# A change to a kernel

A Trainium2 kernel in raw Bass. Each change is traced through the code before it is run; then its result is given, and at the end why.

## The inputs

The reference program's inputs, by name, type and shape:

~~~text
x: float32 [6250, 64]
src: int32 [200000]
dst: int32 [200000]
edge_attr_64: float32 [200000, 64]
edge_type_24: int32 [200000]
L0_gnn_W: float32 [128, 256]
L0_gnn_att: float32 [1, 4, 128]
L0_gnn_bias: float32 [64]
L0_gnn_bn_gamma: float32 [4]
L0_gnn_bn_beta: float32 [4]
L2_gnn_W1: float32 [24, 64, 64]
L2_gnn_W2: float32 [24, 64, 64]
L3_gnn_W_self: float32 [64, 64]
L3_gnn_b_self: float32 [64]
L3_gnn_W_self_high: float32 [64, 64]
L3_gnn_b_self_high: float32 [64]
L3_gnn_W_neigh: float32 [64, 64]
L3_gnn_b_neigh: float32 [64]
L3_gnn_W_neigh_high: float32 [64, 64]
L3_gnn_b_neigh_high: float32 [64]
L3_gnn_W_id: float32 [64, 64]
L3_gnn_b_id: float32 [64]
L3_gnn_w_att_low: float32 [1, 64]
L3_gnn_w_att_high: float32 [1, 64]
L3_gnn_w_att_mlp: float32 [1, 64]
L3_gnn_W_att: float32 [3, 3]
~~~

## The kernel

This version passes the check below. Parts that the changes do not touch are left out, as marked.

~~~python
from contextlib import ExitStack
import numpy as np
import concourse.bass as bass
from concourse import mybir
from concourse.alu_op_type import AluOpType as ALU
F32, BF16, I16, I32, U32 = (mybir.dt.float32, mybir.dt.bfloat16, mybir.dt.int16, mybir.dt.int32,
                             mybir.dt.uint32)
ACT = mybir.ActivationFunctionType
AX = mybir.AxisListType
N, E, D, HEADS, RELS = 6250, 200000, 64, 4, 24
P = 128
NB = 50
NBU = 49
G = 8
T = -(-E // (2 * G * P)) * 2 * G
# ... lines 16 to 21 left out
WK = -(-(W + G) // P)
# ... lines 23 to 27 left out
OUTJ, ROW = HEADS * D, 264
SHIFT = 13
LD = 1 << SHIFT
NU = NBU * P
LIST = 32
# ... lines 33 to 36 left out
TWO = range(2)
assert KC * TC == T and TC <= P and NU <= LD and LISTS * LIST == T
class Mem:
    def __init__(self, nc, tag, side="left"):
        self.nc, self.tag, self.side, self.ctx = nc, tag, side, ExitStack()
    def __enter__(self):
        self.ctx.__enter__()
        return self
    def __exit__(self, *a):
        return self.ctx.__exit__(*a)
    def sb(self, name, shape, dt=F32):
        return self.ctx.enter_context(self.nc.sbuf_tensor(f"{self.tag}_{name}", shape, dt, side=self.side))
    def ps(self, name, shape, dt=F32):
        return self.ctx.enter_context(self.nc.psum_tensor(f"{self.tag}_{name}", shape, dt))
class Own:
    def __init__(self, nc, name):
        self.sem, self.n = nc.alloc_semaphore(name), 0
    def of(self, eng):
        self.eng = eng
        return self
# ... lines 57 to 63 left out
    def __enter__(self):
        self.first = self.nc.next_id()
    def __exit__(self, *a):
        if a[0] is None:
            for n in range(self.first, self.nc.next_id()):
                self.free(f"{self.eng.engine.value}_tmp_{n}")
# ... lines 70 to 76 left out
class Loop:
    def __init__(self, nc, eng, trips):
        self.nc, self.eng, self.fori = nc, eng, eng.Fori(0, trips)
    def __enter__(self):
        self.scratch = Scratch(self.nc, self.eng)
        self.scratch.__enter__()
        self.it = self.fori.__enter__()
        return self.it
    def __exit__(self, *a):
        r = self.fori.__exit__(*a)
        self.scratch.__exit__(*a)
        if a[0] is None:
            for reg in self.it.val.handles:
                self.nc.free_register(reg)
        return r
# ... lines 92 to 95 left out
        self.v_done, self.s_done = Own(nc, "vector_done"), Own(nc, "scalar_done")
    def sem(self, name, keep=False):
        self.made += 1
        made = self.nc.alloc_semaphore(f"{name}_{self.made}")
        if not keep:
            self.stage.append(made)
        return made
# ... lines 103 to 106 left out
    def sem_again(self, name):
        if name not in self.empty:
            self.empty[name] = self.sem(name, True)
        return self.empty[name]
def item_values(nc, eng, row, top):
    _, values = nc.values_load_multi_w_load_instructions(
        row[0:1, :], engines=(eng.engine,), min_val=0, max_val=top,
        skip_runtime_bounds_check_because="the item lists are clamped to this range")
# ... lines 115 to 119 left out
def node_view(ap):
    return ap.rearrange("(b p) d -> p b d", p=P)
def by_block(acc):
    return acc[:, :].rearrange("p (b s) -> p b s", s=P)
def make_constants(net, m):
    nc = net.nc
    net.iota_i = m.sb("iota_i", [P, P], I32)
    net.iota = m.sb("iota", [P, P])
    net.iota_b = m.sb("iota_b", [P, P], BF16)
    net.part = m.sb("part", [P, 1])
    net.ident = m.sb("ident", [P, P])
    net.ones = m.sb("ones", [P, P])
# ... lines 132 to 135 left out
        def _(pool):
            pool.iota(net.iota_i[:, :], [[1, P]], base=0, channel_multiplier=0).then_inc(counted, 1)
            pool.iota(part_i[:, :], [[1, 1]], base=0, channel_multiplier=1).then_inc(counted, 1)
        @block.vector
        def _(v):
            done = net.v_done.of(v)
            v.wait_ge(counted, 2)
            v.memset(net.ones[:, :], 1.0)
            done(v.tensor_copy(net.iota[:, :], net.iota_i[:, :]))
            v.tensor_copy(net.iota_b[:, :], net.iota_i[:, :])
            done(v.tensor_copy(net.part[:, :], part_i[:, :]))
            done(v.tensor_scalar(net.ident[:, :], net.iota[:, :], net.part[:, 0:1], None, ALU.is_equal))
class Norm:
    def __init__(self, net, m):
        self.net = net
        self.blocks = m.sb("h", [P, NB + 1, D])
        self.h = self.blocks[:, 0:NB, :]
        self.sq = m.sb("sq", [P, NB, D])
        self.mean, self.var = m.sb("mean", [P, NB]), m.sb("var", [P, NB])
        self.var_made, self.std_made = net.sem_again("norm_var_made"), net.sem_again("norm_std_made")
    def vector(self, v, x, done, ready=None):
        h, sq, mean, var = self.h, self.sq, self.mean, self.var
# ... lines 158 to 176 left out
def first_norm(net):
    nc, a = net.nc, net.a
    with Mem(nc, "prep") as t:
        x = t.sb("x", [P, NB, D])
        norm = Norm(net, t)
        x_loaded, h_ready, h_stored = net.sem_again("x_loaded"), net.sem_again("x_ready"), net.sem_again("x_stored")
        with nc.Block() as block:
            @block.sync
            def _(sp):
                sp.dma_start(x[:, :, :], node_view(a["x"])).then_inc(x_loaded, 16)
                sp.wait_ge(h_ready, 1).then_inc(h_ready, -1)
                sp.dma_start(node_view(net.h0_d), norm.h).then_inc(h_stored, 16)
                sp.wait_ge(h_stored, 16).then_inc(h_stored, -16)
            @block.vector
            def _(v):
                v.wait_ge(x_loaded, 16).then_inc(x_loaded, -16)
                norm.vector(v, x, net.v_done.of(v), h_ready)
            @block.scalar
            def _(s):
                norm.scalar(s)
def index_lists(net, e, lists):
    nc, a = net.nc, net.a
    net.start_dst = e.sb("start_dst", [P, NB])
    net.lo_b = lists.sb("lo_b", [P, T], BF16)
    net.hi_b = lists.sb("hi_b", [P, T], BF16)
    by_row = lambda ap: ap.rearrange("(k p e) -> p k e", p=TC, e=P)
    with Mem(nc, "il") as t:
# ... lines 204 to 212 left out
        tp = [t.ps(f"tp{q}", [P, 4, P]) for q in TWO]
        loaded = [net.sem(f"il_loaded{n}") for n in TWO]
        rows_made, counted, summed = net.sem("il_rows_made"), net.sem("il_counted"), net.sem("il_summed")
        turned, copied = net.sem("il_turned"), net.sem("il_copied")
# ... lines 217 to 219 left out
            def _(sp):
                for n, name in enumerate(("src", "dst")):
                    sp.dma_start(raw[n][:, :, :], by_row(a[name][0:EP])).then_inc(loaded[n], 16)
            @block.tensor
            def _(pe):
                pe.wait_ge(rows_made, 1)
                for i, (k0, some) in enumerate(chunks):
                    if i >= 2:
                        pe.wait_ge(copied, i - 1)
                    for k in range(some):
                        ins = pe.transpose(tp[i % 2][:, k, 0:TC], flt[:, k0 + k, :], net.ident[0:TC, 0:TC])
                    ins.then_inc(turned, 1)
                pe.wait_ge(counted, 1)
                pe.matmul(tiles[:, :], net.ones[0:TC, :], count[:, :], start=True, stop=True).then_inc(summed, 1)
# ... lines 234 to 255 left out
def histogram_src(net, m):
    nc = net.nc
    GH = 16
    with Mem(nc, "hi") as t:
# ... lines 260 to 264 left out
        counts = t.sb("counts", [P, NBU])
# ... lines 266 to 269 left out
        zeroed, counted, summed, scanned = (net.sem(f"hist_{n}") for n in
# ... lines 271 to 317 left out
        self.net, self.span, self.wk = net, span, wk
# ... lines 319 to 328 left out
        net, span = self.net, self.span
# ... lines 330 to 361 left out
        self.tag, self.wide, self.broadcast = tag, wk * P, broadcast
        self.flat = net.nc.dram_tensor(f"{tag}_flat", [self.wide], dt).ap()
        self.row = m.sb(tag, [P if broadcast else 1, self.wide], dt)
        self.stored, self.loaded = net.sem_again("row_stored"), net.sem_again("row_loaded")
# ... lines 366 to 371 left out
def dst_items(net, m, e):
    nc, a = net.nc, net.a
    net.grel = m.sb("grel", [P, WL], U32)
    net.dloc = m.sb("dloc", [P, WL])
    net.row_u = e.sb("row_u", [P, WL], U32)
    net.ends = e.sb("ends", [P, WL, 2])
    net.lo_b = e.sb("item_lo_b", [P, WL], BF16)
    net.hi_b = e.sb("item_hi_b", [P, WL], BF16)
    rows_dst = Rows(net, m, "row_dst", WK, I32, False)
    net.row_dst = rows_dst.row
    net.row_item = e.sb("row_item", [1, 2, WL], I32)
    item_flat = nc.dram_tensor("row_item_flat", [WL * 2], I32).ap()
    by_item = lambda flat: flat.rearrange("(k p e) -> p k e", p=P, e=P)
    with Mem(nc, "di") as t:
        items = Items(net, t, "item", 1, WK)
        raw = [t.sb(f"raw_{name}", [P, WK, P], I32) for name in ("src", "dst", "rel")]
        src, dst, rel, loc, near, row = (t.sb(x, [P, WK, P]) for x in ("src", "dst", "rel", "loc", "near", "row"))
        row_i = t.sb("row_i", [P, WK, P], I32)
        low, loc_b = t.sb("low", [P, WK, P], BF16), t.sb("loc_b", [P, WK, P], BF16)
# ... lines 391 to 393 left out
        blocks = t.sb("blocks", [P, WK], I32)
        digit = t.sb("digit", [P, WL], I32)
        tp = [t.ps(f"tp{q}", [P, 4, P]) for q in TWO]
# ... lines 397 to 400 left out
        turnable, turned, taken = net.sem("di_turnable"), net.sem("di_turned"), net.sem("di_taken")
# ... lines 402 to 405 left out
            def _(pool):
                items.pool(pool)
                pool.wait_ge(listed, 1)
                for k in range(WK):
                    for r, name in zip(raw, ("src", "dst", "rel")):
                        pool.indirect_dma_start(
                            out=r[:, k, :], out_offset=None,
                            in_=a[name][0:EP].rearrange("(t e) -> t e", e=P),
                            in_offset=bass.IndirectOffsetOnAxis(ap=items.tile_u[:, k:k + 1], axis=0)
                        ).then_inc(raw_gathered, 16)
# ... lines 416 to 433 left out
            def _(pe):
                n = 0
                for i, values in enumerate((loc, row, dst, rel)):
                    pe.wait_ge(turnable, i + 1)
                    for k0, some in chunks:
                        if n >= 2:
                            pe.wait_ge(taken, n - 1)
                        for k in range(some):
                            ins = pe.transpose(tp[n % 2][:, k, :], values[:, k0 + k, :], net.ident[:, :])
                        ins.then_inc(turned, 1)
                        n += 1
# ... lines 445 to 492 left out
    net.row_bsrc, net.row_tsrc, net.bsrc = rows_b.row, rows_t.row, rows_f.row
# ... lines 494 to 496 left out
        def _(pool):
            items.pool(pool)
        @block.vector
        def _(v):
            done = net.v_done.of(v)
            items.vector(v, net.start_src, done)
            v.tensor_copy(both[:, 0, :], items.b128[:, :])
            v.tensor_copy(both[:, 1, :], items.tile_u[:, :]).then_inc(listed, 1)
        @block.sync
        def _(sp):
            sp.wait_ge(listed, 1)
            rows_b.sync(net, sp, both[:, 0, :])
            rows_t.sync(net, sp, both[:, 1, :])
            rows_f.sync(net, sp, items.b128[:, :])
            sp.wait_ge(rows_f.loaded, 48).then_inc(rows_f.loaded, -48)
def node_products(net, e):
    nc, a = net.nc, net.a
    net.products = e.sb("products", [P, NBU, OUTJ])
    with Mem(nc, "np") as t:
        h = t.sb("h", [P, NBU, D])
        wn = t.sb("wn", [D, OUTJ])
        ht = t.sb("ht", [D, NBU * P])
        tp = [t.ps(f"tp{q}", [D, 4, P]) for q in TWO]
        ps = [t.ps(f"ps{q}", [P, 2, OUTJ]) for q in TWO]
        loaded, turned, copied, done, taken = (net.sem("np_" + x) for x in ("loaded", "turned", "copied", "done", "taken"))
# ... lines 522 to 525 left out
            def _(sp):
                sp.dma_start(h[:, :, :], node_view(net.h0_d[0:NU, :])).then_inc(loaded, 16)
                sp.dma_start(wn[:, :], a["W"][0:D, :]).then_inc(loaded, 16)
# ... lines 529 to 546 left out
            def _(s):
                for i, (b0, some) in enumerate(lots):
                    s.wait_ge(turned, i + 1)
                    s.copy(ht[:, b0 * P:(b0 + some) * P], tp[i % 2][:, 0:some, :].rearrange("d k e -> d (k e)")
                           ).then_inc(copied, 1)
            @block.vector
            def _(v):
                for i, (b0, some) in enumerate(pairs):
                    v.wait_ge(done, i + 1)
                    v.tensor_copy(net.products[:, b0:b0 + some, :], ps[i % 2][:, 0:some, :]).then_inc(taken, 1)
def edge_pass(net, e):
    nc, a = net.nc, net.a
    GP = G * P
    HALF = G // 2
# ... lines 561 to 565 left out
    before = e.sb("before", [P, P])
# ... lines 567 to 585 left out
    products = net.products[:, :, :].rearrange("p b f -> p (b f)")
# ... lines 587 to 589 left out
    tp = e.ps("tp", [P, HALF, P])
    z = [e.ps(f"z{p}", [P, 2, WIDE]) for p in TWO]
    at = e.ps("at", [P, 512])
# ... lines 593 to 600 left out
    sem = lambda name, keep=False: net.sem("edge_" + name, keep)
    weights_loaded, spare_made = sem("weights_loaded"), sem("spare_made")
# ... lines 603 to 609 left out
    turned, feats_ready = sem("turned"), sem("feats_ready")
    z_ready, z_free = sem("z_ready"), sem("z_free")
    exp_made, soft_ready, half_cleared = (sem(x) for x in ("exp_made", "soft_ready", "half_cleared"))
    moved, saved, at_ready, at_free = sem("moved"), sem("saved"), sem("at_ready"), sem("at_free")
# ... lines 614 to 616 left out
        sem(x) for x in ("out_i_made", "out_j_made", "ranked", "multiplied", "dotted", "picked", "based"))
    with nc.Block() as block:
# ... lines 619 to 680 left out
        def _(s):
# ... lines 682 to 690 left out
            def turn(q):
                pairs = feats[q][0:D, :].rearrange("p (i t e) -> p i t e", t=2, e=P)
                s.wait_ge(turned, 1).then_inc(turned, -1)
                for t in TWO:
                    ins = s.copy(pairs[:, :, t, :], tp[t * D:(t + 1) * D, :, :])
                ins.then_inc(feats_ready, 1)
# ... lines 697 to 727 left out
        def _(pe):
            def turn(q, landed):
                pe.wait_ge(gathered[q], landed)
                for i in range(HALF):
                    ins = pe.transpose(tp[:, i, :], gath[q][:, i * P:(i + 1) * P], net.ident[:, :])
                ins.then_inc(turned, 1)
# ... lines 734 to 763 left out
            with Loop(nc, pe, GROUPS) as it:
                for q in TWO:
# ... lines 766 to 768 left out
                    blocks = item_values(nc, pe, item[q][0:1, 1, :], (NBU - 1) * OUTJ)
# ... lines 770 to 867 left out
def edge_softmax(net, m):
    nc, a = net.nc, net.a
    view = net.rows_d[0:EP].rearrange("(p c) r -> p c r", c=T)
    with Mem(nc, "sm") as t:
# ... lines 872 to 885 left out
        ps = t.ps("ps", [P, HEADS])
# ... lines 887 to 895 left out
        shifted, raised = net.sem("sm_shifted"), net.sem("sm_raised")
# ... lines 897 to 921 left out
            def _(pool):
                pool.iota(mask_i, [[1, T]], base=0, channel_multiplier=T).then_inc(mask_made, 1)
                pool.wait_ge(counted_ends, 1)
                scatter_counts(net, pool, LISTS_SOFTMAX)
# ... lines 926 to 930 left out
            def _(pe):
                for n, keeps in enumerate((k_d, k_f, k_b, k_f, k_b)):
                    if n == 1:
                        sum_over_edges(pe)
                    pe.wait_ge(ends_made, n + 1)
                    pe.transpose(ps_l[:, 0, :], s2[:, :], net.ident[:, :])
                    pe.transpose(ps_l[:, 1, :], keeps[:, :], net.ident[:, :]).then_inc(ends_turned, 1)
                    pe.wait_ge(carry_made, n + 1)
                    pe.transpose(ps[:, :], carry[:, :], net.ident[0:HEADS, 0:HEADS]).then_inc(carry_turned, 1)
# ... lines 940 to 1054 left out
def add_items(net, v, acc, blk, added, sums, cols):
    nc = net.nc
    blocks = item_values(nc, v, blk, NBU * P)
# ... lines 1058 to 1094 left out
def attention_sum(net, acc):
# ... lines 1096 to 1099 left out
    with Mem(nc, "at") as t:
# ... lines 1101 to 1109 left out
        ps = [t.ps(f"ps{q}", [P, GS, P]) for q in TWO]
        sem = lambda name: net.sem("at_" + name)
        loaded = [sem(f"loaded{r}") for r in range(4)]
        weighted, placed, squared, onehot, messaged, summed, added = (
# ... lines 1114 to 1162 left out
            def _(pool):
                scatter_counts(net, pool, LISTS_ATTENTION)
# ... lines 1165 to 1214 left out
def dense_sum(net, tag, source, wide, target, add):
    nc = net.nc
    RING = 3
    halves = ((0, 25), (25, NBU))
    most = 25 * P
    with Mem(nc, tag) as t:
        cnt = [t.sb(f"cnt{r}", [P, most]) for r in range(RING)]
        turn = t.sb("turn", [wide, most])
        ps = t.ps("ps", [wide, most])
        tp = t.ps("tp", [P, 512])
        some = 512 // wide
        count_rows = net.count_d[0:NU * LD].rearrange("(b p c) -> b p c", p=P, c=LD)
        sem = lambda name: net.sem_again("dense_" + name)
        loaded = [sem(f"loaded{r}") for r in range(RING)]
        cnt_free, summed, moved, turned, taken = (sem(x) for x in ("cnt_free", "summed", "moved", "turned", "taken"))
        with nc.Block() as block:
            @block.sync
            def _(sp):
                sp.sem_inc(cnt_free, RING)
                n = 0
                for b0, b1 in halves:
                    for b in range(NBU):
                        sp.wait_ge(cnt_free, 1).then_inc(cnt_free, -1)
                        sp.dma_start(cnt[n % RING][:, 0:(b1 - b0) * P], count_rows[b, :, b0 * P:b1 * P]
                                     ).then_inc(loaded[n % RING], 16)
                        n += 1
                sp.wait_ge(cnt_free, RING).then_inc(cnt_free, -RING)
            @block.tensor
            def _(pe):
                n = 0
                for b0, b1 in halves:
                    cols = (b1 - b0) * P
# ... lines 1247 to 1258 left out
                    for i, k0 in enumerate(range(0, b1 - b0, some)):
                        if i:
                            pe.wait_ge(taken, 1).then_inc(taken, -1)
# ... lines 1262 to 1264 left out
                        ins.then_inc(turned, 1)
                    pe.wait_ge(taken, 1).then_inc(taken, -1)
            @block.vector
            def _(v):
                for b0, b1 in halves:
                    cols = (b1 - b0) * P
                    v.wait_ge(summed, 1).then_inc(summed, -1)
                    v.tensor_copy(turn[:, 0:cols], ps[:, 0:cols]).then_inc(moved, 1)
                    for k0 in range(0, b1 - b0, some):
                        k1 = min(k0 + some, b1 - b0)
                        v.wait_ge(turned, 1).then_inc(turned, -1)
                        here = target[:, b0 + k0:b0 + k1, 0:wide]
                        got = tp[:, 0:(k1 - k0) * wide].rearrange("p (k w) -> p k w", w=wide)
                        if add:
                            v.tensor_tensor(here, here, got, ALU.add).then_inc(taken, 1)
                        else:
                            v.tensor_copy(here, got).then_inc(taken, 1)
def gather_sum(net, tag, table, index, acc, cols, ones=False):
    nc = net.nc
    RING = 4
    GROUPS = W // G
    TRIPS, REST = GROUPS // RING, GROUPS % RING
    LIST = RING * G
    wide = cols + (1 if ones else 0)
    with Mem(nc, tag) as t:
        got = [t.sb(f"got{r}", [P, G, wide + wide % 2]) for r in range(RING)]
# ... lines 1291 to 1295 left out
        ps = [t.ps(f"ps{q}", [P, G, P]) for q in TWO]
        sem = lambda name: net.sem_again("gather_" + name)
        gathered, before = net.gathered, list(net.gathered_before)
# ... lines 1299 to 1302 left out
        got_free, onehot, summed, ps_free, added, ones_made = (
            sem(x) for x in ("got_free", "onehot", "summed", "ps_free", "added", "ones_made"))
        placed, squared, oh_free = sem("placed"), sem("squared"), sem("oh_free")
        with nc.Block() as block:
            @block.sync
            def _(sp):
                def lists(w0, i):
                    sp.wait_ge(idx_free, 1).then_inc(idx_free, -1)
                    sp.dma_start(idx[i][:, :], index[:, bass.ds(w0, LIST)]).then_inc(idx_ready[i], 16)
                    sp.wait_ge(blk_free, 1).then_inc(blk_free, -1)
                    sp.dma_start(blk[i][:, :], net.row_dst[:, bass.ds(w0, LIST)]).then_inc(blk_ready[i], 16)
# ... lines 1314 to 1322 left out
            def _(pool):
# ... lines 1324 to 1331 left out
                pool.sem_inc(got_free, RING)
# ... lines 1333 to 1340 left out
                pool.wait_ge(got_free, RING).then_inc(got_free, -RING)
            @block.tensor
            def _(pe):
                def sums(r, landed, list_done):
# ... lines 1345 to 1353 left out
                    ins.then_inc(summed, 1)
# ... lines 1355 to 1363 left out
            def _(s):
                def one_hots(w0, q):
                    s.wait_ge(oh_free, 1).then_inc(oh_free, -1)
                    s.copy(loc[q][:, :], net.dloc[:, bass.ds(w0, G)]).then_inc(placed, 1)
# ... lines 1368 to 1373 left out
                    s.activation(oh[q][:, :, :], far[q][:, :, :], ACT.Relu, bias=1.0, scale=-1.0).then_inc(onehot, 1)
# ... lines 1375 to 1380 left out
            def _(v):
                def add(r, i):
                    q = r % 2
                    v.wait_ge(summed, 1).then_inc(summed, -1)
# ... lines 1385 to 1392 left out
                done(v.memset(acc[:, :], 0.0))
                v.sem_inc(ones_made, 1)
                with Loop(nc, v, TRIPS // 2) as it:
                    for i in TWO:
                        v.wait_ge(blk_ready[i], 16).then_inc(blk_ready[i], -16)
                        for r in range(RING):
# ... lines 1399 to 1404 left out
def after_attention(net, acc, bias, norm):
    nc, a, x = net.nc, net.a, net.x
    loaded = net.sem_again("x_loaded")
    with nc.Block() as block:
        @block.sync
        def _(sp):
            sp.dma_start(x[:, :, :], node_view(a["x"])).then_inc(loaded, 16)
            sp.dma_start(bias[:, :], a["bias"].partition_broadcast(P)).then_inc(loaded, 16)
        @block.gpsimd
        def _(pool):
            scatter_counts(net, pool, LISTS - LISTS_SOFTMAX - LISTS_ATTENTION)
        @block.vector
        def _(v):
            done = net.v_done.of(v)
            v.wait_ge(loaded, 32).then_inc(loaded, -32)
            done(v.scalar_tensor_tensor(x[:, :, :], by_block(acc)[:, :, 0:D], 1.0 / HEADS, x[:, :, :],
                                        ALU.mult, ALU.add))
            done(v.tensor_tensor(x[:, :, :], x[:, :, :], bias[:, None, :].to_broadcast([P, NB, D]), ALU.add))
            norm.vector(v, x, done)
        @block.scalar
        def _(s):
            norm.scalar(s)
def norm_of_x(net, norm):
    with net.nc.Block() as block:
        @block.vector
        def _(v):
            norm.vector(v, net.x, net.v_done.of(v))
        @block.scalar
        def _(s):
            norm.scalar(s)
def degrees(net, acc):
    nc = net.nc
    deg_made, root_made = net.sem("l2_deg_made"), net.sem("l2_root_made")
    with nc.Block() as block:
        @block.vector
        def _(v):
            done = net.v_done.of(v)
            v.tensor_scalar(net.norm[:, :], by_block(acc)[:, :, D], 1.0, None, ALU.max).then_inc(deg_made, 1)
            v.wait_ge(deg_made, 1)
            done(v.reciprocal(net.rdeg[:, :], net.norm[:, :]))
            v.wait_ge(root_made, 1)
            done(v.reciprocal(net.isqrt[:, :], net.root[:, :]))
        @block.scalar
        def _(s):
            s.wait_ge(deg_made, 1)
            s.activation(net.root[:, :], net.norm[:, :], ACT.Sqrt).then_inc(root_made, 1)
def relation_table(net, tag, h, w, table):
    nc = net.nc
    wide = RELS * D
    part = wide // 3
    RING = 4
    lots = [(b0, min(4, NB - b0)) for b0 in range(0, NB, 4)]
    with Mem(nc, tag) as t:
        ws = t.sb("ws", [P, RELS, D])
        ht = t.sb("ht", [P, NB * P])
        out = [t.sb(f"out{r}", [P, wide]) for r in range(RING)]
        tp = [t.ps(f"tp{q}", [D, 4, P]) for q in TWO]
        ps = [t.ps(f"ps{q}", [P, wide]) for q in TWO]
        blocks = table.rearrange("(b p) f -> p b f", p=P)
        sem = lambda name: net.sem_again("table_" + name)
        weights_loaded, cleared = sem("weights_loaded"), sem("cleared")
        turned = [sem(f"turned{q}") for q in TWO]
        tp_free = [sem(f"tp_free{q}") for q in TWO]
        done, done_too, ps_free_s, ps_free_v = (sem(x) for x in ("done", "done_too", "ps_free_s", "ps_free_v"))
        emptied_s, emptied_v = sem("emptied_s"), sem("emptied_v")
        out_free, out_free_too = sem("out_free"), sem("out_free_too")
        stored = [sem(f"stored{r}") for r in range(RING)]
        with nc.Block() as block:
            @block.sync
            def _(sp):
                with nc.allow_non_contiguous_dma("weights by relation, once"):
                    sp.dma_start(ws[0:D, :, :], w.rearrange("r d f -> d r f")).then_inc(weights_loaded, 16)
                sp.sem_inc(out_free, RING)
                sp.sem_inc(out_free_too, RING)
# ... lines 1479 to 1482 left out
                for b in range(NB):
# ... lines 1484 to 1487 left out
                    sp.dma_start(blocks[:, b:b + 1, :], out[b % RING][:, :].unsqueeze(1)).then_inc(stored[b % RING], 16)
                    if b >= 2:
                        sp.wait_ge(stored[(b - 2) % RING], 16).then_inc(stored[(b - 2) % RING], -16)
                        sp.sem_inc(out_free, 1)
                        sp.sem_inc(out_free_too, 1)
                for b in (NB - 2, NB - 1):
                    sp.wait_ge(stored[b % RING], 16).then_inc(stored[b % RING], -16)
                sp.wait_ge(out_free, RING - 2).then_inc(out_free, 2 - RING)
                sp.wait_ge(out_free_too, RING - 2).then_inc(out_free_too, 2 - RING)
# ... lines 1497 to 1499 left out
            def _(pe):
                for i, (b0, some) in enumerate(lots):
                    pe.wait_ge(tp_free[i % 2], 1).then_inc(tp_free[i % 2], -1)
                    for k in range(some):
                        ins = pe.transpose(tp[i % 2][:, k, :], h[:, b0 + k, :], net.ident[:, :])
                    ins.then_inc(turned[i % 2], 1)
                pe.wait_ge(weights_loaded, 16).then_inc(weights_loaded, -16)
# ... lines 1507 to 1509 left out
                for b in range(NB):
                    pe.wait_ge(ps_free_s, 1).then_inc(ps_free_s, -1)
                    pe.wait_ge(ps_free_v, 1).then_inc(ps_free_v, -1)
                    for c in range(3):
                        ins = pe.matmul(ps[b % 2][:, c * 512:(c + 1) * 512], ht[:, b * P:(b + 1) * P],
                                        ws[:, 8 * c:8 * c + 8, :].rearrange("d r f -> d (r f)"), start=True, stop=True)
                    ins.then_inc(done, 1)
            @block.vector
            def _(v):
                v.memset(ws[D:P, :, :], 0.0).then_inc(cleared, 1)
                v.memset(ht[D:P, :], 0.0).then_inc(cleared, 1)
                for i, (b0, some) in enumerate(lots):
                    if i % 2 == 0:
                        v.wait_ge(turned[0], 1).then_inc(turned[0], -1)
                        v.tensor_copy(ht[0:D, b0 * P:(b0 + some) * P],
                                      tp[0][:, 0:some, :].rearrange("d k e -> d (k e)")).then_inc(tp_free[0], 1)
                for b in range(NB):
                    v.wait_ge(done_too, 1).then_inc(done_too, -1)
                    v.wait_ge(out_free_too, 1).then_inc(out_free_too, -1)
                    v.tensor_copy(out[b % RING][:, 2 * part:wide], ps[b % 2][:, 2 * part:wide]).then_inc(emptied_v, 1)
            @block.scalar
            def _(s):
                for i, (b0, some) in enumerate(lots):
                    if i % 2:
                        s.wait_ge(turned[1], 1).then_inc(turned[1], -1)
                        s.copy(ht[0:D, b0 * P:(b0 + some) * P],
                               tp[1][:, 0:some, :].rearrange("d k e -> d (k e)")).then_inc(tp_free[1], 1)
                for b in range(NB):
                    s.wait_ge(done, 1).then_inc(done, -1)
                    s.sem_inc(done_too, 1)
                    s.wait_ge(out_free, 1).then_inc(out_free, -1)
                    s.copy(out[b % RING][:, 0:2 * part], ps[b % 2][:, 0:2 * part]).then_inc(emptied_s, 1)
def relation_mean(net, tag, acc, h, last):
    nc, v = net.nc, net.nc.vector
    with nc.Block() as block:
        @block.vector
        def _(v):
            done = net.v_done.of(v)
            done(v.tensor_tensor(h[:, 0:NB, :], by_block(acc)[:, :, 0:D],
                                 net.rdeg[:, :].unsqueeze(2).to_broadcast([P, NB, D]), ALU.mult))
# ... lines 1550 to 1567 stand in the diff
                for i, name in enumerate(("self", "self_high", "id", "neigh", "neigh_high")):
# ... lines 1569 to 1681 stand in the diff
    dram = lambda name, shape: nc.dram_tensor(name, shape, F32).ap()
    net.src_d = nc.dram_tensor("src_d", [WL * P], I16).ap()
    net.low_d = nc.dram_tensor("low_d", [WL * P], BF16).ap()
    net.loc_d = nc.dram_tensor("loc_d", [WL * P], BF16).ap()
    net.h0_d = dram("h0_d", [NPAD, D])
    net.count_d = dram("count_d", [NU * LD + EP])
    net.rows_d = dram("rows_d", [EP + G * P, ROW])
    net.weight_d = dram("weight_d", [EP, HEADS])
    rel_d = [dram(f"rel{i}_d", [NPAD, RELS * D]) for i in range(2)]
    net.spare_d = dram("spare_d", [2, P, 1])
    with nc.allow_non_contiguous_dma("columns of the edge rows, once"), Mem(nc, "all", "right") as m:
        make_constants(net, m)
        first_norm(net)
        with Mem(nc, "edge") as e:
            net.start_src = e.sb("start_src", [P, NB])
            net.first = e.sb("first", [P, NBU])
            with Mem(nc, "lists") as lists:
                index_lists(net, e, lists)
                histogram_src(net, e)
            dst_items(net, m, e)
            source_items(net, m, e)
# ... lines 1703 to 1711 stand in the diff
        net.retire()
        with Mem(nc, "net") as t:
            net.x = t.sb("x", [P, NB, D])
            acc = t.sb("acc", [P, NB * P])
            bias = t.sb("bias", [P, D])
            net.norm, net.rdeg, net.root, net.isqrt = (t.sb(x, [P, NB]) for x in ("norm", "rdeg", "root", "isqrt"))
            attention_sum(net, acc)
            with Mem(nc, "l1") as n:
# ... lines 1720 to 1725 stand in the diff
                for i in range(2):
                    relation_table(net, f"l2t{i}", norm.blocks, a[f"W{i + 1}"], rel_d[i])
                    gather_sum(net, f"l2s{i}", rel_d[i].rearrange("n (r f) -> (n r) f", f=D), net.grel, acc, D, i == 0)
                    if i == 0:
# ... lines 1730 to 1743 stand in the diff
    return out
def kernel(**inputs):
    from concourse.bass_utils import run_bass_kernel_spmd
    i = {k: np.asarray(v) for k, v in inputs.items()}
    arrays = {
        "x": pad_to(i["x"], NPAD), "src": pad_to(i["src"], EP + G * P, PAD_NODE), "dst": pad_to(i["dst"], EP, PAD_NODE),
        "rel": pad_to(i["edge_type_24"], EP),
        "edge_t": np.ascontiguousarray(pad_to(i["edge_attr_64"], EP + G * P).T),
        "W": i["L0_gnn_W"], "att": i["L0_gnn_att"][0], "bias": i["L0_gnn_bias"],
        "gamma": i["L0_gnn_bn_gamma"], "beta": i["L0_gnn_bn_beta"],
        "W1": i["L2_gnn_W1"], "W2": i["L2_gnn_W2"], "W_att": i["L3_gnn_W_att"],
    }
    for name in ("self", "self_high", "id", "neigh", "neigh_high"):
        arrays["Wt_" + name] = np.ascontiguousarray(i["L3_gnn_W_" + name].T)
        arrays["b_" + name] = i["L3_gnn_b_" + name]
    for name in ("low", "high", "mlp"):
        arrays["att_" + name] = i["L3_gnn_w_att_" + name][0]
    nc = bass.Bass("TRN2", target_bir_lowering=False, num_devices=1)
# ... lines 1762 to 1767 left out
~~~

## The check

Each version is built for the chip and then run in the instruction-level simulator with its race detector on. The run must end, and the outputs must be finite and agree with the reference within bounds. A version can fail by a data race, a semaphore race, a deadlock, NaN or inf, wrong values, a read of memory that it has not written, or a refusal by the build. The simulator fills memory that was never written with NaN and refuses most reads of bytes that still belong to an earlier tile. The race detector takes semaphore waits and drains, with what follows from them, as order. Queue order serves between TensorE's matmuls and transposes, except in the row-tile case below; on another engine it does not order a compute instruction's write after an earlier compute instruction's read, whatever the distance. It also counts as data races, when nothing orders them, two engines on one PSUM bank and 32-partition quadrant, reads included; two matmuls from different row tiles of one tiling mode into one bank and quadrant; and two Pool instructions in which different Q7 cores both read or both write the same 16 partitions, the cores being counted from each operand's start partition. A wait on an engine's compute instruction covers its earlier compute instructions. Most reads of SBUF or PSUM bytes last written under another tensor's name are refused, padding included.

## Change 1, to the kernel above

~~~diff
--- before.py
+++ after.py
@@ -1550,18 +1550,38 @@
             done(v.tensor_scalar(h[:, 0:NB, :], h[:, 0:NB, :], 0.0, None, ALU.max))
             if last:
                 done(v.tensor_tensor(net.x[:, :, :], net.x[:, :, :], h[:, 0:NB, :], ALU.add))
-def channel_tables(net, h, own, table):
+def channel_layer(net, norm, acc, own, table):
     nc, a = net.nc, net.a
+    RING = 3
+    halves = ((0, 25), (25, NB))
+    used = lambda b1: min(b1, NBU)
+    most = 25 * P
+    wide = 2 * D
     with Mem(nc, "ch") as t:
         ws = t.sb("ws", [D + 1, 5 * D])
-        hs = [t.sb(f"hs{q}", [P, D + 1]) for q in TWO]
-        nb = [t.sb(f"nb{q}", [P, 1]) for q in TWO]
         ht = [t.sb(f"ht{q}", [D + 1, P]) for q in TWO]
-        tp = t.ps("tp", [D + 1, P])
-        ps = [t.ps(f"ps{q}", [P, 5 * D]) for q in TWO]
-        sem = lambda name: net.sem(f"ch_{name}")
-        weights_loaded, taken, turned, copied, done, kept, scaled, normed = (
-            sem(x) for x in ("weights_loaded", "taken", "turned", "copied", "done", "kept", "scaled", "normed"))
+        cnt = [t.sb(f"cnt{r}", [P, most]) for r in range(RING)]
+        wa = t.sb("wa", [P, 3, D])
+        w3 = t.sb("w3", [P, 3, 3])
+        lg = t.sb("lg", [P, 25, 3])
+        at = t.sb("at", [P, 25, 3])
+        pr = t.sb("pr", [P, 25, 3])
+        mx = t.sb("mx", [P, 25])
+        turn = norm.sq[:, :, :].rearrange("p b d -> p (b d)")
+        tmp = norm.blocks[:, 0:25, :]
+        ps = t.ps("ps", [P, most])
+        tp = t.ps("tp", [P, 512])
+        product, row = tp[:, 0:5 * D], tp[0:D, 512 - P:512]
+        some = 512 // wide
+        target = by_block(acc)
+        count_rows = net.count_d[0:NU * LD].rearrange("(b p c) -> b p c", p=P, c=LD)
+        sem = lambda name: net.sem("ch_" + name)
+        loaded = [sem(f"loaded{r}") for r in range(RING)]
+        cnt_free, summed, moved, turned, taken = (sem(x) for x in ("cnt_free", "summed", "moved", "turned", "taken"))
+        weights_loaded, mix_loaded, row_turned, copied, done, kept, scaled = (
+            sem(x) for x in ("weights_loaded", "mix_loaded", "row_turned", "copied", "done", "kept", "scaled"))
+        logits, squashed, shifted, raised = (sem(x) for x in ("logits", "squashed", "shifted", "raised"))
+        mixed, stored = sem("mixed"), sem("stored")
         with nc.Block() as block:
             @block.sync
             def _(sp):
@@ -1569,113 +1589,136 @@
                     sp.dma_start(ws[0:D, i * D:(i + 1) * D], a["Wt_" + name]).then_inc(weights_loaded, 16)
                     sp.dma_start(ws[D:D + 1, i * D:(i + 1) * D],
                                  a["b_" + name].rearrange("(a d) -> a d", a=1)).then_inc(weights_loaded, 16)
+                sp.sem_inc(cnt_free, RING)
+                n = 0
+                for b0, b1 in halves:
+                    cols = (used(b1) - b0) * P
+                    for b in range(NBU):
+                        sp.wait_ge(cnt_free, 1).then_inc(cnt_free, -1)
+                        sp.dma_start(cnt[n % RING][:, 0:cols], count_rows[b, :, b0 * P:b0 * P + cols]
+                                     ).then_inc(loaded[n % RING], 16)
+                        n += 1
+                        if n == RING:
+                            for i, name in enumerate(("low", "high", "mlp")):
+                                sp.dma_start(wa[:, i, :], a["att_" + name].partition_broadcast(P)
+                                             ).then_inc(mix_loaded, 16)
+                            sp.dma_start(w3[:, :, :], a["W_att"].partition_broadcast(P)).then_inc(mix_loaded, 16)
+                for b0, b1 in halves:
+                    sp.wait_ge(mixed, 1).then_inc(mixed, -1)
+                    sp.dma_start(node_view(net.out)[:, b0:b1, :], net.x[:, b0:b1, :]).then_inc(stored, 16)
+                sp.wait_ge(stored, 32)
             @block.tensor
             def _(pe):
-                def turn(q):
+                def turn_row(b):
+                    if b:
+                        pe.wait_ge(scaled, 1).then_inc(scaled, -1)
+                    pe.transpose(row, norm.blocks[:, b, :], net.ident[:, :]).then_inc(row_turned, 1)
+                def products(b):
+                    pe.wait_ge(copied, 1).then_inc(copied, -1)
+                    pe.matmul(product, ht[b % 2][:, :], ws[:, :], start=True, stop=True).then_inc(done, 1)
+                pe.wait_ge(weights_loaded, 160)
+                for b in TWO:
+                    turn_row(b)
+                    products(b)
+                n = 0
+                for b0, b1 in halves:
+                    blocks = used(b1) - b0
+                    cols = blocks * P
+                    for b in range(NBU):
+                        pe.wait_ge(loaded[n % RING], 16).then_inc(loaded[n % RING], -16)
+                        for c in range(0, cols, 512):
+                            if c == 3 * 512 and b0 == 0 and b + 2 < NB:
+                                turn_row(b + 2)
+                            ins = pe.matmul(ps[:, c:min(c + 512, cols)], table[:, b, :],
+                                            cnt[n % RING][:, c:min(c + 512, cols)], start=b == 0, stop=b == NBU - 1)
+                        if b < NBU - 1:
+                            ins.then_inc(cnt_free, 1)
+                        else:
+                            ins.then_inc(summed, 1)
+                        if b0 == 0 and b + 2 < NB:
+                            products(b + 2)
+                        n += 1
+                    if b0 == 0:
+                        pe.wait_ge(scaled, 1).then_inc(scaled, -1)
+                    pe.wait_ge(moved, 1).then_inc(moved, -1)
+                    pe.sem_inc(cnt_free, 1)
+                    for i, k0 in enumerate(range(0, blocks, some)):
+                        if i:
+                            pe.wait_ge(taken, 1).then_inc(taken, -1)
+                        for k in range(k0, min(k0 + some, blocks)):
+                            ins = pe.transpose(tp[:, (k - k0) * wide:(k - k0 + 1) * wide],
+                                               turn[:, k * P:(k + 1) * P], net.ident[:, :])
+                        ins.then_inc(turned, 1)
                     pe.wait_ge(taken, 1).then_inc(taken, -1)
-                    pe.transpose(tp[:, :], hs[q][:, :], net.ident[:, :]).then_inc(turned, 1)
-                pe.sem_inc(scaled, 2)
-                pe.wait_ge(weights_loaded, 160)
-                turn(0)
-                with Loop(nc, pe, NB // 2):
-                    for q in TWO:
-                        pe.wait_ge(copied, 1).then_inc(copied, -1)
-                        turn(1 - q)
-                        pe.wait_ge(scaled, 1).then_inc(scaled, -1)
-                        pe.matmul(ps[q][:, :], ht[q][:, :], ws[:, :], start=True, stop=True).then_inc(done, 1)
+            @block.scalar
+            def _(s):
+                for b in range(NB):
+                    s.wait_ge(done, 1).then_inc(done, -1)
+                    s.activation(own[:, b, :], product[:, 0:3 * D], ACT.Relu).then_inc(kept, 1)
+                for _ in halves:
+                    s.wait_ge(logits, 1).then_inc(logits, -1)
+                    s.activation(lg[:, :, :], lg[:, :, :], ACT.Sigmoid).then_inc(squashed, 1)
+                    s.wait_ge(shifted, 1).then_inc(shifted, -1)
+                    s.activation(at[:, :, :], at[:, :, :], ACT.Exp).then_inc(raised, 1)
             @block.vector
             def _(v):
-                def take(b, q):
-                    v.tensor_copy(hs[q][:, 0:D], h[:, bass.ds(b, 1), :].rearrange("p b d -> p (b d)")
-                                  ).then_inc(taken, 1)
-                def copy_turned(q):
-                    v.wait_ge(turned, 1).then_inc(turned, -1)
-                    v.tensor_copy(ht[q][:, :], tp[:, :]).then_inc(copied, 1)
                 own_done = net.v_done.of(v)
-                for q in TWO:
-                    own_done(v.memset(hs[q][:, D:D + 1], 1.0))
-                take(0, 0)
-                copy_turned(0)
-                with Loop(nc, v, NB // 2) as it:
+                def tables():
                     for q in TWO:
-                        b = it * 2 + q
-                        take(b + 1, 1 - q)
-                        v.tensor_copy(nb[q][:, :], net.isqrt[:, bass.ds(b, 1)]).then_inc(normed, 1)
-                        copy_turned(1 - q)
-                        v.wait_ge(normed, 1).then_inc(normed, -1)
+                        own_done(v.memset(ht[q][D:D + 1, :], 1.0))
+                    for b in range(NB):
+                        v.wait_ge(row_turned, 1).then_inc(row_turned, -1)
+                        v.tensor_copy(ht[b % 2][0:D, :], row).then_inc(copied, 1)
                         v.wait_ge(kept, 1).then_inc(kept, -1)
-                        v.tensor_scalar(table[:, bass.ds(b, 1), :].rearrange("p b f -> p (b f)"),
-                                        ps[q][:, 3 * D:5 * D], 0.0, nb[q][:, 0:1], ALU.max,
+                        v.tensor_scalar(table[:, b, :], product[:, 3 * D:5 * D], 0.0, net.isqrt[:, b:b + 1], ALU.max,
                                         ALU.mult).then_inc(scaled, 1)
-            @block.scalar
-            def _(s):
-                with Loop(nc, s, NB // 2) as it:
-                    for q in TWO:
-                        b = it * 2 + q
-                        s.wait_ge(done, 1).then_inc(done, -1)
-                        s.activation(own[:, bass.ds(b, 1), :].rearrange("p b f -> p (b f)"),
-                                     ps[q][:, 0:3 * D], ACT.Relu).then_inc(kept, 1)
-def channel_mix(net, acc, own):
-    nc, a = net.nc, net.a
-    with Mem(nc, "mix") as t:
-        wa = t.sb("wa", [P, 3, D])
-        w3 = t.sb("w3", [P, 3, 3])
-        tmp = t.sb("tmp", [P, NB, D])
-        lg = t.sb("lg", [P, NB, 3])
-        at = t.sb("at", [P, NB, 3])
-        pr = t.sb("pr", [P, NB, 3])
-        mx = t.sb("mx", [P, NB])
-        logits, squashed, shifted, raised = (
-            net.sem(f"mix_{x}") for x in ("logits", "squashed", "shifted", "raised"))
-        loaded, mixed, stored = net.sem_again("x_loaded"), net.sem_again("x_ready"), net.sem_again("x_stored")
-        by_node = lambda x, n: x[:, :].unsqueeze(2).to_broadcast([P, NB, n])
-        with nc.Block() as block:
-            @block.sync
-            def _(sp):
-                for i, name in enumerate(("low", "high", "mlp")):
-                    sp.dma_start(wa[:, i, :], a["att_" + name].partition_broadcast(P)).then_inc(loaded, 16)
-                sp.dma_start(w3[:, :, :], a["W_att"].partition_broadcast(P)).then_inc(loaded, 16)
-                sp.wait_ge(mixed, 1)
-                sp.dma_start(node_view(net.out), net.x[:, :, :]).then_inc(stored, 16)
-                sp.wait_ge(stored, 16)
-            @block.scalar
-            def _(s):
-                s.wait_ge(logits, 1)
-                s.activation(lg[:, :, :], lg[:, :, :], ACT.Sigmoid).then_inc(squashed, 1)
-                s.wait_ge(shifted, 1)
-                s.activation(at[:, :, :], at[:, :, :], ACT.Exp).then_inc(raised, 1)
-            @block.vector
-            def _(v):
-                done = net.v_done.of(v)
-                v.wait_ge(loaded, 64)
-                for i, op in ((0, ALU.add), (1, ALU.subtract)):
-                    o = own[:, :, i * D:(i + 1) * D]
-                    done(v.tensor_tensor(tmp[:, :, :], by_block(acc)[:, :, i * D:(i + 1) * D],
-                                         by_node(net.rdeg, D), ALU.mult))
-                    done(v.tensor_tensor(o, o, tmp[:, :, :], op))
-                for i in range(3):
-                    done(v.tensor_tensor(tmp[:, :, :], own[:, :, i * D:(i + 1) * D],
-                                         wa[:, i:i + 1, :].to_broadcast([P, NB, D]), ALU.mult))
-                    done(v.tensor_reduce(lg[:, :, i], tmp[:, :, :], AX.X, ALU.add))
-                v.sem_inc(logits, 1)
-                v.wait_ge(squashed, 1)
-                for j in range(3):
-                    done(v.tensor_tensor(pr[:, :, :], lg[:, :, :], w3[:, j:j + 1, :].to_broadcast([P, NB, 3]),
-                                         ALU.mult))
-                    done(v.tensor_reduce(at[:, :, j], pr[:, :, :], AX.X, ALU.add))
-                done(v.tensor_scalar(at[:, :, :], at[:, :, :], 1.0 / 3.0, None, ALU.mult))
-                done(v.tensor_reduce(mx[:, :], at[:, :, :], AX.X, ALU.max))
-                v.tensor_tensor(at[:, :, :], at[:, :, :], by_node(mx, 3), ALU.subtract).then_inc(shifted, 1)
-                v.wait_ge(raised, 1)
-                done(v.tensor_reduce(mx[:, :], at[:, :, :], AX.X, ALU.add))
-                done(v.reciprocal(mx[:, :], mx[:, :]))
-                done(v.tensor_scalar(mx[:, :], mx[:, :], 3.0, None, ALU.mult))
-                done(v.tensor_tensor(at[:, :, :], at[:, :, :], by_node(mx, 3), ALU.mult))
-                for i in range(3):
-                    done(v.tensor_tensor(tmp[:, :, :], own[:, :, i * D:(i + 1) * D],
-                                         at[:, :, i:i + 1].to_broadcast([P, NB, D]), ALU.mult))
-                    done(v.tensor_tensor(net.x[:, :, :], net.x[:, :, :], tmp[:, :, :], ALU.add))
-                v.sem_inc(mixed, 1)
+                def sums(b0, b1):
+                    blocks = used(b1) - b0
+                    cols = blocks * P
+                    v.wait_ge(summed, 1).then_inc(summed, -1)
+                    v.tensor_copy(turn[:, 0:cols], ps[:, 0:cols]).then_inc(moved, 1)
+                    for k0 in range(0, blocks, some):
+                        k1 = min(k0 + some, blocks)
+                        v.wait_ge(turned, 1).then_inc(turned, -1)
+                        got = tp[:, 0:(k1 - k0) * wide].rearrange("p (k w) -> p k w", w=wide)
+                        ins = v.tensor_copy(target[:, b0 + k0:b0 + k1, 0:wide], got).then_inc(taken, 1)
+                def mix(b0, b1):
+                    n = b1 - b0
+                    by_node = lambda x, m: x.unsqueeze(2).to_broadcast([P, n, m])
+                    rdeg, x, mine = net.rdeg[:, b0:b1], net.x[:, b0:b1, :], own[:, b0:b1, :]
+                    got = target[:, b0:b1, :]
+                    for i, op in ((0, ALU.add), (1, ALU.subtract)):
+                        o = mine[:, :, i * D:(i + 1) * D]
+                        own_done(v.tensor_tensor(tmp, got[:, :, i * D:(i + 1) * D], by_node(rdeg, D), ALU.mult))
+                        own_done(v.tensor_tensor(o, o, tmp, op))
+                    for i in range(3):
+                        own_done(v.tensor_tensor(tmp, mine[:, :, i * D:(i + 1) * D],
+                                                 wa[:, i:i + 1, :].to_broadcast([P, n, D]), ALU.mult))
+                        own_done(v.tensor_reduce(lg[:, :, i], tmp, AX.X, ALU.add))
+                    v.sem_inc(logits, 1)
+                    v.wait_ge(squashed, 1).then_inc(squashed, -1)
+                    for j in range(3):
+                        own_done(v.tensor_tensor(pr[:, :, :], lg[:, :, :], w3[:, j:j + 1, :].to_broadcast([P, n, 3]),
+                                                 ALU.mult))
+                        own_done(v.tensor_reduce(at[:, :, j], pr[:, :, :], AX.X, ALU.add))
+                    own_done(v.tensor_scalar(at[:, :, :], at[:, :, :], 1.0 / 3.0, None, ALU.mult))
+                    own_done(v.tensor_reduce(mx[:, :], at[:, :, :], AX.X, ALU.max))
+                    v.tensor_tensor(at[:, :, :], at[:, :, :], by_node(mx[:, :], 3), ALU.subtract).then_inc(shifted, 1)
+                    v.wait_ge(raised, 1).then_inc(raised, -1)
+                    own_done(v.tensor_reduce(mx[:, :], at[:, :, :], AX.X, ALU.add))
+                    own_done(v.reciprocal(mx[:, :], mx[:, :]))
+                    own_done(v.tensor_scalar(mx[:, :], mx[:, :], 3.0, None, ALU.mult))
+                    own_done(v.tensor_tensor(at[:, :, :], at[:, :, :], by_node(mx[:, :], 3), ALU.mult))
+                    for i in range(3):
+                        own_done(v.tensor_tensor(tmp, mine[:, :, i * D:(i + 1) * D],
+                                                 at[:, :, i:i + 1].to_broadcast([P, n, D]), ALU.mult))
+                        own_done(v.tensor_tensor(x, x, tmp, ALU.add))
+                    v.sem_inc(mixed, 1)
+                tables()
+                v.wait_ge(mix_loaded, 64)
+                for b0, b1 in halves:
+                    sums(b0, b1)
+                    mix(b0, b1)
 def build(nc, a, out):
     net = Net(nc, a)
     net.out = out
@@ -1703,9 +1746,11 @@
             node_products(net, e)
             net.retire()
             edge_pass(net, e)
-        net.aidx, net.aval = m.sb("aidx", [P, T], U32), m.sb("aval", [P, T])
-        net.list_idx = [m.sb(f"list_idx{i}", [P, LIST], U32) for i in TWO]
-        net.list_val = [m.sb(f"list_val{i}", [P, LIST]) for i in TWO]
+        counts = Mem(nc, "counts", "right")
+        counts.__enter__()
+        net.aidx, net.aval = counts.sb("aidx", [P, T], U32), counts.sb("aval", [P, T])
+        net.list_idx = [counts.sb(f"list_idx{i}", [P, LIST], U32) for i in TWO]
+        net.list_val = [counts.sb(f"list_val{i}", [P, LIST]) for i in TWO]
         net.placed, net.listed, net.lists_done = ([net.sem(f"count_placed{i}", True) for i in TWO],
                                                  net.sem("count_listed", True), 0)
         edge_softmax(net, m)
@@ -1720,6 +1765,7 @@
                 norm = Norm(net, n)
                 after_attention(net, acc, bias, norm)
                 dense_sum(net, "l1s", lambda b: norm.blocks[:, b, :], D, net.x, True)
+            counts.__exit__(None, None, None)
             with Mem(nc, "l2") as n:
                 norm = Norm(net, n)
                 norm_of_x(net, norm)
@@ -1730,14 +1776,10 @@
                         degrees(net, acc)
                     relation_mean(net, f"l2m{i}", acc, norm.blocks, i == 1)
             own = t.sb("own", [P, NB, 3 * D])
-            with Mem(nc, "l3t") as o:
-                table = o.sb("table", [P, NB, 2 * D])
-                with Mem(nc, "l3") as n:
-                    norm = Norm(net, n)
-                    norm_of_x(net, norm)
-                    channel_tables(net, norm.blocks, own, table)
-                dense_sum(net, "l3s", lambda b: table[:, b, :], 2 * D, by_block(acc), False)
-            channel_mix(net, acc, own)
+            table = t.sb("table", [P, NB, 2 * D])
+            norm = Norm(net, t)
+            norm_of_x(net, norm)
+            channel_layer(net, norm, acc, own, table)
 def pad_to(a, n, fill=0):
     out = np.full((n,) + a.shape[1:], fill, a.dtype)
     out[:a.shape[0]] = a
~~~

### Trace

1. The diff, hunk by hunk.
- `channel_tables` becomes `channel_layer(net, norm, acc, own, table)`. New buffers are `cnt[0..2]` of 12800 bytes per partition, `wa`, `w3`, `lg`, `at`, `pr` and `mx`. `turn` is a view of `norm.sq` and `tmp` a view of `norm.blocks`. PSUM holds `ps` [128, 3200] and `tp` [128, 512], with `product` at columns 0–319 and `row` at 384–511 of `tp`.
- Sync streams counts (`cnt_free`, `loaded`), loads the mix weights (`mix_loaded`) and stores in two halves (`mixed`, `stored`).
- TensorE interleaves table products with count matmuls (`row_turned`, `copied`, `done`, `scaled`, `summed`, `moved`, `turned`, `taken`).
- ScalarE does Relu, Sigmoid and Exp. VectorE runs `tables`, then `sums` and `mix` per half. `channel_mix` and its own Block go.
- `aidx`, `aval` and the list buffers move to `counts`, closed before `l2`.
- `build` puts `table` and `norm` in `t` and calls one layer.

2. PSUM layout. `ps` is 12800 bytes, which is 7 banks when rounded up, and `tp` is one bank: 8 in all. Could `tp` start inside the last bank of `ps`? The removed code had `tp` of 512 bytes and two `ps` of 1280 bytes. Packed without rounding, its second `ps` would run from 1792 to 3072, across a bank edge for one matmul. That version passed, so rounding to banks is the reading the code supports. Each `ps` chunk of 512 columns then fills one bank, and the seventh has 128 columns.

3. The `tp` bank in the table phase. `turn_row(0)` transposes into `row`; VectorE waits `row_turned`, copies to `ht[0]`, and increments `copied`. `products(0)` waits `copied` and writes `product`. ScalarE waits `done`, writes `own[:, 0, :]`, and increments `kept`. VectorE waits `kept`, writes `table[:, 0, :]`, and increments `scaled`. `turn_row(1)` starts with `pe.wait_ge(scaled, 1)`. Each access to the bank therefore follows the last, so no two engines meet there.

4. Is `table[:, b, :]` made before its count matmul? Before the loop, `turn_row(1)` consumed scaled(0). At b = 0, chunk c = 1536, `turn_row(2)` consumes scaled(1), ahead of b = 1. At b = 47, `turn_row(49)` consumes scaled(48), ahead of b = 48. The `if b0 == 0` wait takes scaled(49). There are 50 increments and 49 + 1 waits, so this balances.

5. `ht` reuse. VectorE's copy for b + 2 follows its wait on kept(b), which follows done(b), the matmul that read that slot. The ones row at partition 64 is completed by `own_done` before any `copied`. K is 65 for both `ht` and `ws`. The transpose input is [128, 64] and its output [64, 128], which fits `row`.

6. Counts ring. SP gives 3 credits; PE gives 48 by matmul plus 1 by `pe.sem_inc` per half, so 101 against 98 taken. Load n = 3 needs the credit of n = 0, on the same slot. Load n = 51 (slot 0) needs the credit of n = 48, issued after `moved`, and `moved` follows `summed`. `loaded[r]` is consumed before that slot's next DMA starts. The ring holds.

7. Mix weights. `n == RING` is true once, and four DMAs make 64, matching `v.wait_ge(mix_loaded, 64)`. SP never waits for `mixed` before all counts are issued, so no cycle forms here.

8. The two halves. Half 0 has 25 blocks, 3200 columns and 7 groups of at most 4. Half 1 has `used(50) - 25` = 24 blocks, 3072 columns and 6 groups. PE waits on `taken` 6 + 1 and then 5 + 1 times; VectorE gives 7 and 6. `turned` matches. Half 1's first matmuls overwrite `ps` after `moved`, with `start` at b = 0.

9. `turn` and `tmp`. VectorE rewrites `turn` in half 1 after seeing every `turned` of half 0, so PE's reads are over. `tmp` overwrites blocks 0–24 only after `row_turned` for block 49 was waited on. Both are views of tensors that keep their names. Block 49 of `acc` is untouched by `sums`, as it was when the sum went only to NBU.

10. The removed Block boundary. The sum into `acc` used to be a Block of its own in `dense_sum`, with `channel_mix` reading `by_block(acc)` in a later Block. Now `sums(b0, b1)` and `mix(b0, b1)` follow each other on VectorE. What orders the reads of `acc` in `mix`?
The writer is `ins = v.tensor_copy(target[:, b0 + k0:b0 + k1, 0:wide], got).then_inc(taken, 1)`. For groups 0 to 5 of half 0, PE waits on `taken` before the next transposes, whose `turned` VectorE then waits on; those copies are covered through PE.
Group 6 (k0 = 24, block 24) is the last. Its `taken` goes only to PE, and VectorE waits on nothing that follows. `ins` is assigned but never passed to `own_done`.

11. The next VectorE instruction is `own_done(v.tensor_tensor(tmp, got[:, :, i * D:(i + 1) * D], by_node(rdeg, D), ALU.mult))`, with `got = target[:, b0:b1, :]`. It reads blocks 0–24, block 24 columns 0–63 included. `own_done` takes an instruction already issued, so its wait comes after that read. The `mix_loaded` wait stands before `sums`, too early. The Trainium skill's VectorE page says the per-instruction DRAIN does not make a same-engine read-after-write safe, and that a tail just written was measured stale without a semaphore. Nothing orders this pair. In half 1 the last group, blocks 45–48, is read the same way.

12. Rest of `mix`. Each later dependent pair goes through `own_done`, or through `logits`/`squashed` and `shifted`/`raised`. `v.sem_inc(mixed, 1)` follows an `own_done`. The first store reads `x` blocks 0–24 while VectorE writes 25–49, and `stored` 32 needs both DMAs. Operands are legal: `net.isqrt[:, b:b + 1]` is a [P, 1] scalar, and `product` is the only PSUM input.

13. Space. Named buffers of `t` and `ch` come to about 172 KB. The constants and item rows in `m` depend on left-out lines, so the total cannot be formed. Whether `edge_softmax` puts anything in `m` above `counts` also stands in left-out lines.

14. Weighing. The ring, the bank sharing and the table interleave are closed by their waits. The unordered pair of step 11 is there on every schedule: a VectorE write of `acc` block 24 and the VectorE read straight after it, with no semaphore or drain between. The forecast is a data race, first met at the start of `mix(0, 25)`.

Verdict before the run: it fails with a data race (chance of passing: 6 in 100).

### Result

The version failed with a data race.

~~~text
RaceCondition: Single-core race (core 0)
READ(net_acc) without proper synchronization with prior op WRITE(net_acc) which is DVE instruction #13463, but this READ is only synchronized with DVE instructions through #13462.
Prior Instruction I-11576 : DVE TensorCopy out=[dt.float32@net_acc_set+3072:[[6400, 128], [1, 128]]] in=[dt.float32@ch_tp_set:[[512, 128], [1, 128]]]  update:S[ch_taken_174]++1
Current Instruction I-11577 : DVE TensorTensor out=[dt.float32@net_h_set:[[3264, 128], [1, 1600]]] in=[dt.float32@net_acc_set:[[6400, 128], [128, 25], [1, 64]], dt.float32@net_rdeg_set:[[50, 128], [1, 25], [0, 64]]] op=AluOpType.mult  update:S[vector_done]++1
~~~

## Trying a fix

Steps 10 and 11 found it: the prior `TensorCopy` writes 128 columns at offset 3072, block 24, and increments only `ch_taken_174`; the current `TensorTensor` reads 25 blocks of `net_acc`. A repair needs VectorE to wait on that copy before `mix`; `sums` serves both halves.

~~~diff
--- before.py
+++ after.py
@@ -1682,5 +1682,6 @@
                         v.wait_ge(turned, 1).then_inc(turned, -1)
                         got = tp[:, 0:(k1 - k0) * wide].rearrange("p (k w) -> p k w", w=wide)
-                        ins = v.tensor_copy(target[:, b0 + k0:b0 + k1, 0:wide], got).then_inc(taken, 1)
+                        own_done(v.tensor_copy(target[:, b0 + k0:b0 + k1, 0:wide], got))
+                        v.sem_inc(taken, 1)
                 def mix(b0, b1):
                     n = b1 - b0
~~~

`own_done` makes VectorE wait for each copy into `acc`, so the last group of either half has landed before `mix` reads it. `v.sem_inc(taken, 1)` follows that wait, so TensorE still learns that `tp` was read, and the 7 and 6 increments still match its waits. No space is added. The remaining risk is a fault later in `mix` or in the stores that this race hid; the waits printed there appear closed. Chance of passing: 88 in 100.

The patched version passed the check.

The run confirms that with VectorE waiting on these copies the kernel passes the check; the patched version was not run on a chip. The patch cures the fault and keeps the merged layer. It orders more copies than it must: groups before the last in each half were covered through `turned`, and `taken` is now given only after the wait. Wrapping the last group alone, ahead of `mix`, would also serve.

## Why change 1 failed

A VectorE read of bytes that an earlier VectorE instruction wrote needs a wait, direct or through another engine, or an explicit drain between the two: queue order does not serve, and by the Trainium skill's VectorE page neither does the per-instruction DRAIN. Before the change the reader stood in a later Block, whose boundary likely supplied that order. Harm to a chip is unclear. The page measured stale tails, but this read reaches block 24 only after 24 × 64 = 1536 elements per partition.

The trace in hindsight. Steps 10 and 11 decided it, and they hold. Recounted: 50 `scaled` increments against 49 + 1 waits, 101 credits against 98 taken, 7 and 6 groups, and about 172 KB of named buffers (172220 bytes). Step 11's same pair in half 1 is not in the printed message, which names only the pair of half 0. The patched version's pass settles, for the simulator, the space and PSUM-packing doubts of steps 13 and 2. How `own_done` waits rests on left-out lines.

To carry over. When two Blocks are merged, list each pair of accesses to the same bytes that the boundary ordered, the same-engine read-after-write included. Check the last trip of a producer loop, whose semaphore may go only to another engine with no wait coming back.
